# A change to a kernel

A Trainium2 kernel in raw Bass. Each change is traced through the code before it is run; then its result is given, and at the end why.

## The inputs

The reference program's inputs, by name, type and shape:

~~~text
x: float32 [3125, 128]
src: int32 [100000]
dst: int32 [100000]
edge_type_8: int32 [100000]
L0_gnn_weight: float32 [4, 128, 128]
L0_gnn_w_ih: float32 [384, 128]
L0_gnn_w_hh: float32 [384, 128]
L0_gnn_b_ih: float32 [384]
L0_gnn_b_hh: float32 [384]
L1_gnn_W0: float32 [128, 128]
L1_gnn_b0: float32 [128]
L1_gnn_W1: float32 [128, 128]
L1_gnn_b1: float32 [128]
L2_gnn_weight: float32 [8, 128, 128]
L2_gnn_self_weight: float32 [128, 128]
L3_gnn_W_in: float32 [128, 256]
L3_gnn_b_in: float32 [256]
L3_gnn_router_W: float32 [3, 512, 8]
L3_gnn_router_b: float32 [3, 8]
L3_gnn_weak_W: float32 [3, 4, 256, 256]
L3_gnn_weak_b: float32 [3, 4, 256]
L3_gnn_strong_W1: float32 [3, 4, 256, 512]
L3_gnn_strong_b1: float32 [3, 4, 512]
L3_gnn_strong_W2: float32 [3, 4, 512, 256]
L3_gnn_strong_b2: float32 [3, 4, 256]
L3_gnn_conf_W: float32 [3, 256, 1]
L3_gnn_conf_b: float32 [3, 1]
L3_gnn_W_out: float32 [256, 128]
L3_gnn_b_out: float32 [128]
~~~

## The kernel

This version passes the check below. Parts that the changes do not touch are left out, as marked.

~~~python
from contextlib import ExitStack
import numpy as np
import concourse.bass as bass
from concourse import mybir
dt = mybir.dt
F32, F16, BF16, F8 = dt.float32, dt.float16, dt.bfloat16, dt.float8e4
I32, U16, U8 = dt.int32, dt.uint16, dt.uint8
ALU = mybir.AluOpType
ACT = mybir.ActivationFunctionType
AX = mybir.AxisListType
P = 128
BANK = 512
WN = 4
SLOTS = 2
ALIGN = 32
GW = 8
COUNT_MAX = 7
EPS = 1e-5
FIXED = 4096.0
def build_program(nc, x, src, dst, et, g_w, g_ih, g_hh, g_bih, g_bhh, c_w0, c_b0, c_w1, c_b1,
                  r_w, r_self, m_win, m_bin, m_rw, m_rb, m_ww, m_wb, m_w1, m_b1, m_w2, m_b2,
                  m_cw, m_cb, m_wout, m_bout, out):
    N, D = x.shape
    E = src.shape[0]
    NT = -(-N // P)
    NP = NT * P
# ... lines 27 to 37 left out
    CH = [(c, min(BANK, N - c)) for c in range(0, N, BANK)]
    EP = 125
# ... lines 40 to 45 left out
    engines = {"pe": nc.tensor, "dve": nc.vector, "act": nc.scalar, "pool": nc.gpsimd, "sp": nc.sync}
# ... lines 47 to 54 left out
    def need(k, *tokens):
        for t in tokens:
            if t is None:
                continue
            if isinstance(t, list):
                need(k, *t)
                continue
            sem, value = t
            if seen[k].get(sem.name, 0) < value:
                engines[k].wait_ge(sem, value)
                seen[k][sem.name] = value
    slots = {}
    def dma(k, name, out_, in_, **kw):
        if name not in slots:
            slots[name] = [top.enter_context(nc.semaphore(f"dma_{name}")), 0]
        s = slots[name]
        engines[k].dma_start(out_, in_, **kw).then_inc(s[0], 16)
        s[1] += 16
        return s[0], s[1]
    def gather(name, out_, table, idx):
        if name not in slots:
            slots[name] = [top.enter_context(nc.semaphore(f"dma_{name}")), 0]
        s = slots[name]
        nc.gpsimd.indirect_dma_start(out=out_, out_offset=None, in_=table,
                                     in_offset=bass.IndirectOffsetOnAxis(ap=idx, axis=0)).then_inc(s[0], 16)
        s[1] += 16
        return s[0], s[1]
    def V(inst):
        return tick("dve", inst)
    def S(inst):
        return tick("act", inst)
    def G(inst):
        return tick("pool", inst)
    def T(inst):
        return tick("pe", inst)
# ... lines 90 to 92 left out
    def sbuf(ctx, name, shape, dtype):
        made.append(name)
        return ctx.enter_context(nc.sbuf_tensor(f"{name}_{len(made)}", shape, dtype))
    def barrier():
        nc.all_engine_barrier()
    vec, act, pool, pe, sp = nc.vector, nc.scalar, nc.gpsimd, nc.tensor, nc.sync
# ... lines 99 to 105 left out
    invd_row = nc.dram_tensor("invd_row", (N,), F32).ap()
    SUMS = NREL * NP + P
    feat = nc.dram_tensor("features", (NP, D), F32).ap()
    sums = nc.dram_tensor("edge_sums", (SUMS, D), F32).ap()
    degs8 = nc.dram_tensor("type_degrees", (SUMS, D), F32).ap()
# ... lines 111 to 113 left out
    bank = [top.enter_context(nc.psum_tensor(f"bank{i}", [P, BANK], F32)) for i in range(8)]
    A = sbuf(top, "counts", [P, NT, NC], F8)
    ident = sbuf(top, "ident", [P, P], F32)
    ones_bf = sbuf(top, "ones_bf", [P, 1], BF16)
# ... lines 118 to 120 left out
    xn = sbuf(top, "x_nodes", [P, NT, D], F32)
    t_ones = V(vec.memset(ones_f[:], 1.0))
    t_onesb = V(vec.memset(ones_bf[:], 1.0))
    need("pool", t_ones)
    t_ident = G(pool.affine_select(out=ident[:], in_=ones_f[:], compare_op=ALU.is_equal, fill=0.0, base=0,
                                   pattern=[[-1, P]], channel_multiplier=1))
# ... lines 127 to 130 left out
    for i0 in range(0, NT - 1, 4):
        t_x.append(dma("sp", f"x_{i0}", xn[:, i0:i0 + 4, :],
                       x[i0 * P:(i0 + 4) * P, :].rearrange("(i p) f -> p i f", p=P)))
    with scope() as c1:
        thr = sbuf(c1, "thr", [P, WB], F32)
        row = sbuf(c1, "row", [P, WB], I32)
        with scope() as c0:
# ... lines 138 to 140 left out
            ld = [dma("sp", "l" + n, ew[n][:], a.rearrange("(p c) -> p c", p=EP))
# ... lines 142 to 164 left out
            t_lb = dma("sp", "last_in", lastb[:], bass.AP(last_dram.tensor, 0, [[0, P], [1, NLG]]))
# ... lines 166 to 179 left out
        with scope() as c0:
# ... lines 181 to 186 left out
            def v(inst):
                need("dve", V(inst))
# ... lines 189 to 216 left out
            for i in range(3):
                for b in range(WB):
                    for j in range(SLOTS):
# ... lines 220 to 225 left out
                        src_ = bank[k][:, 0:P].rearrange("p (g w) -> p g w", w=GW)
# ... lines 227 to 253 left out
        for g in range(NG):
            q = g % 2
            sc = [scal[:, i, g].rearrange("p j w -> p (j w)")[:, None, :] for i in range(3)]
# ... lines 257 to 269 left out
            for w in range(GW):
# ... lines 271 to 279 left out
                for j in range(SLOTS):
# ... lines 281 to 285 left out
                    t_h = pe.matmul(ho, oh_w[q][:, :, u], oh_c[q][:, :, u], start=(j == 0), stop=(j == SLOTS - 1))
# ... lines 287 to 331 left out
    bank_free = [None] * 8
    scale_tmp = {}
    fast = True
# ... lines 335 to 338 left out
    def sum_all(nm):
        if not fast:
            scatter_sum(nm, sums, [("src", "to_dst")])
    def now(k):
        return done[k], count[k]
    def v(inst):
        t_ = V(inst)
        need("dve", t_)
        return t_
    def s_(inst):
        t_ = S(inst)
        need("act", t_)
# ... lines 351 to 358 stand in the diff
            sq_ = sbuf(c, "ln_sq", [P, NT, D], F32)
            st_ = sbuf(c, "ln_st", [P, 3, NT], F32)
            need("dve", *t_x)
            v(vec.tensor_reduce(st_[:, 0, :], xn[:], axis=AX.X, op=ALU.add))
# ... lines 363 to 380 left out
    def to_feature_rows(ht, hn, width=N):
        toks = []
        for i0 in range(0, NT, 4):
# ... lines 384 to 386 left out
            for i in range(i0, min(i0 + 4, NT)):
                r_ = rows_of(i)
                tt = pe.transpose(bank[k][:, w_:w_ + r_], hn[0:r_, i, :], ident[0:r_, 0:r_])
                w_ += r_
            need("act", T(tt))
# ... lines 392 to 425 stand in the diff
            bank_free[bk] = v(vec.tensor_scalar(h16[0:r_, i0:i0 + n_, :], s3, scale, None, ALU.mult))
            return [bank_free[bk]]
        hi, lo = (h16[0:r_, part, i0:i0 + n_, :] for part in range(2))
        need("act", tok)
        t1_ = S(act.activation(hi, s3, ACT.Copy, scale=scale))
        need("dve", tok, t1_)
        bank_free[bk] = V(vec.scalar_tensor_tensor(lo, s3, scale, hi, ALU.mult, ALU.subtract))
        return [t1_, bank_free[bk]]
# ... lines 434 to 456 left out
    def scatter_sum(nm, target, passes):
# ... lines 458 to 460 left out
        with scope() as c:
# ... lines 462 to 472 left out
            wide_, eq, before, msg, cur, new = (take(P) for _ in range(6))
# ... lines 474 to 488 left out
            need("pool", G(pool.affine_select(out=low[:], in_=ones_f[:], compare_op=ALU.is_gt, fill=0.0, base=0,
                                              pattern=[[-1, P]], channel_multiplier=1)))
            need("pool", G(pool.iota(spare[:], pattern=[[0, 1]], base=NREL * NP, channel_multiplier=1,
                                     allow_small_or_imprecise_dtypes=True)))
            for from_, to_ in passes:
# ... lines 494 to 498 left out
                with nc.Fori(0, ET) as t_:
                    vec.tensor_copy(gi[:], frm[:, bass.ds(t_, 1)]).then_inc(s_dve, 1)
                    vec.tensor_copy(si[:], to[:, bass.ds(t_, 1)]).then_inc(s_dve, 1)
# ... lines 502 to 506 left out
                    pool.indirect_dma_start(out=msg[:], out_offset=None, in_=feat,
                                            in_offset=bass.IndirectOffsetOnAxis(ap=gi[:], axis=0)).then_inc(s_feat, 16)
                    pool.indirect_dma_start(out=cur[:], out_offset=None, in_=target,
                                            in_offset=bass.IndirectOffsetOnAxis(ap=si[:], axis=0)).then_inc(s_sum, 16)
                    pe.wait_ge(s_dve, 4)
                    pe.matmul(bank[0][:, 0:P], wide_[:], ident[:], start=True, stop=True).then_inc(s_pe, 1)
# ... lines 513 to 515 left out
                    vec.tensor_tensor(before[:], eq[:], low[:], ALU.mult).then_inc(s_dve, 1)
                    vec.wait_ge(s_dve, 6)
                    vec.tensor_reduce(rep[:], before[:], axis=AX.X, op=ALU.max).then_inc(s_dve, 1)
                    vec.wait_ge(s_dve, 7)
                    vec.scalar_tensor_tensor(before[:, 0:1], spare[:], sf[:, 0:1], rep[:], ALU.subtract, ALU.mult).then_inc(s_dve, 1)
                    vec.wait_ge(s_dve, 8)
                    vec.tensor_tensor(wi[:], before[:, 0:1], sf[:], ALU.add).then_inc(s_dve, 1)
# ... lines 523 to 527 left out
                    vec.tensor_tensor(new[:], bank[1][:, 0:P], cur[:], ALU.add).then_inc(s_dve, 1)
                    pool.wait_ge(s_dve, 10)
                    pool.indirect_dma_start(out=target, out_offset=bass.IndirectOffsetOnAxis(ap=wi[:], axis=0),
                                            in_=new[:], in_offset=None).then_inc(s_put, 16)
# ... lines 532 to 535 left out
                    pool.dma_reset(range(s_feat.num, s_put.num + 1))
                    for s in loop_sems:
                        pool.sem_clear(s)
# ... lines 539 to 558 stand in the diff
        with scope() as c1:
            nd = sbuf(c1, "nd", [EP, 3, N // EP], F32)
            if fast:
                degs = sbuf(c1, "degs", [1, N], F32)
# ... lines 563 to 586 left out
    def symmetric_steps(ctx):
# ... lines 588 to 592 left out
        for j in range(NT):
# ... lines 594 to 600 left out
            for i0 in range(0, NT, 4):
# ... lines 602 to 604 left out
                for i in range(n_):
                    m = pe.transpose(bank[k][:, i * P:(i + 1) * P], rs[:, (i0 + i) * P:(i0 + i + 1) * P].bitcast(F32), ident[:])
                t_t = T(m)
# ... lines 608 to 613 stand in the diff
        scale_tmp["sym"] = free_cols
        yield
    def step(bg):
        next(bg, None)
    def block_gru():
        with scope() as c:
            hn = sbuf(c, "g_hn", [P, NT, D], F32)
            layer_norm(hn)
            NL = g_w.shape[0]
            h16 = [feature_pair(c, f"g_h16{i}") for i in range(2)]
            ht = sbuf(c, "g_ht", [P, N], F32)
# ... lines 625 to 646 left out
            t_h = split_fixed(h16[0], hn)
            t_ht = to_feature_rows(ht, hn)
# ... lines 649 to 652 left out
            bg = symmetric_steps(c) if fast else iter(())
            BR, BZ, BI, BH, BM, BT = 2, 3, 4, 5, 6, 7
            last_use = {}
            def gate(ci, l, t_agg):
                c_, cw = CH[ci]
                q = ci % 2
                ag, m_, r_, z_, t_, n_ = (buf[b][q][:, 0:cw] for b in ("ag", "m", "r", "z", "t", "n"))
# ... lines 660 to 688 left out
                v(vec.tensor_tensor(t_, t_, z_, ALU.mult))
                last_use[("dve", q)] = t0 = v(vec.tensor_tensor(h_, t_, n_, ALU.add))
                return t0
# ... lines 692 to 717 stand in the diff
    def block_gcn():
        with scope() as c:
            hn = sbuf(c, "c_hn", [P, NT, D], F32)
            layer_norm(hn)
            h16 = feature_pair(c, "c_h16")
# ... lines 723 to 727 left out
            sc = sbuf(c, "c_sc", [P, 4], F32)
            buf = {n_: [sbuf(c, f"c_{n_}{i}", [P, BANK], F32) for i in range(2)] for n_ in ("ag", "t", "o")}
            ld = [dma("sp", "c_w0", w01[0][:], c_w0), dma("sp", "c_w1", w01[1][:], c_w1),
                  dma("act", "c_b0", b01[:, 0:1], c_b0.rearrange("(p a) -> p a", a=1)),
                  dma("act", "c_b1", b01[:, 1:2], c_b1.rearrange("(p a) -> p a", a=1)),
                  dma("sp", "c_dinv", dinv[:], bass.AP(dinv_row.tensor, 0, [[0, P], [1, N]]))]
            t_h = split_fixed(h16, hn)
            for k in ("pe", "act", "dve"):
# ... lines 736 to 745 stand in the diff
                need("act", t_agg[ci], use.get(("ag", q)), use.get(("t", q)))
                bank_free[q] = t0 = S(act.activation(ag, bank[q][:, 0:cw], ACT.Copy, scale=1.0 / FIXED))
                need("pe", t0, bank_free[2 + q])
                use[("ag", q)] = t0 = T(pe.matmul(bank[2 + q][:, 0:cw], w01[0][:], ag, start=True, stop=True))
                need("act", t0)
                bank_free[2 + q] = t0 = S(act.activation(t_, bank[2 + q][:, 0:cw], ACT.Identity, bias=b01[:, 0:1]))
                need("dve", t0)
                use[("t", q)] = v(vec.tensor_tensor(y_, t_, dinv[:, c_:c_ + cw], ALU.mult))
                v(vec.tensor_reduce(mx[:, ci:ci + 1], y_, axis=AX.X, op=ALU.max, apply_absolute_value=True))
# ... lines 755 to 775 stand in the diff
                bank_free[q] = v(vec.scalar_tensor_tensor(ag, bank[q][:, 0:cw], sc[:, 2:3], yt[:, c_:c_ + cw],
                                                          ALU.mult, ALU.add))
                t0 = v(vec.tensor_tensor(ag, ag, dinv[:, c_:c_ + cw], ALU.mult))
                need("pe", t0, bank_free[2 + q])
                use[("ag", q)] = t0 = T(pe.matmul(bank[2 + q][:, 0:cw], w01[1][:], ag, start=True, stop=True))
# ... lines 781 to 791 stand in the diff
            h16 = feature_pair(c, "r_h16")
# ... lines 793 to 904 stand in the diff
        KB = H // P
        NWK, NSG = m_ww.shape[1], m_w1.shape[1]
        NE = NWK + NSG
        FB = m_w1.shape[3] // P
        with scope() as c:
            h2 = sbuf(c, "m_h", [P, NT, H], F32)
            bcast = sbuf(c, "m_bias", [P, NE * H], F32)
            agg = sbuf(c, "m_agg", [P, KB, BANK], F32)
            hT = sbuf(c, "m_hT", [P, KB, BANK], F32)
# ... lines 914 to 919 stand in the diff
            t_prio = G(pool.iota(prio[:], pattern=[[-1, NE]], base=NE, channel_multiplier=0,
                                 allow_small_or_imprecise_dtypes=True))
            t_wo = [dma("act", "m_wo", wout[:], m_wout.rearrange("(k p) o -> p k o", p=P)),
                    dma("act", "m_bo", bout[:], bass.AP(m_bout.tensor, m_bout.offset, [[0, P], [1, D]]))]
            with scope() as c0:
# ... lines 925 to 931 left out
                ld = [dma("act", "m_win", win[:], m_win),
# ... lines 933 to 936 left out
                for i0 in range(0, NT, 4):
# ... lines 938 to 945 left out
                    for k in range(n_):
                        b_ = (i0 + k) % 6
# ... lines 948 to 953 left out
            with scope() as c0:
                h16 = feature_pair(c0, "m_h16", H)
# ... lines 956 to 966 left out
                invd = sbuf(c0, "m_invd", [P, BANK], F32)
# ... lines 968 to 972 left out
                for l in range(NLAY):
                    ld_r = [dma("act", "m_rw", rw[:, :, 0:NE], m_rw[l].rearrange("(k p) e -> p k e", p=P)),
                            dma("act", "m_cw", rw[:, 0:KB, NE:NE + 1], m_cw[l].rearrange("(k p) e -> p k e", p=P), allow_slow_non_contiguous=True),
                            dma("act", "m_rb", rb[:, 0:NE], bass.AP(m_rb.tensor, m_rb.offset + l * NE, [[0, P], [1, NE]])),
                            dma("act", "m_cb", rb[:, NE:NE + 1], bass.AP(m_cb.tensor, m_cb.offset + l, [[0, P], [1, 1]]))]
                    ld_w1 = [dma("sp", f"m_w1{e}", w1[:, e], m_w1[l, e].rearrange("(k p) f -> p k f", p=P)) for e in range(NSG)]
                    ld_b1 = dma("act", "m_b1", b1[:], m_b1[l].rearrange("e (k p) -> p (e k)", p=P), allow_slow_non_contiguous=True)
                    ld_w2 = [dma("sp", f"m_w2{e}", w2[:, e], m_w2[l, e].rearrange("(k p) h -> p k h", p=P)) for e in range(NSG)]
# ... lines 981 to 987 stand in the diff
                    t0 = v(vec.tensor_reduce(sc[0:1, 1:2], bank[6][0:1, 0:P], axis=AX.X, op=ALU.max))
                    need("pe", t0)
                    t0 = T(pe.matmul(bank[7][:, 0:1], ones_f[0:1, :], sc[0:1, 1:2], start=True, stop=True))
# ... lines 991 to 995 left out
                    t_h = []
                    if not fast:
                        t_h = [v(vec.tensor_scalar(h16, h2[:], sc[:, 1:2], None, ALU.mult))]
# ... lines 999 to 1004 left out
                    use = {}
                    t_route = {}
                    t_agg = {}
                    def edges(ci):
# ... lines 1009 to 1015 stand in the diff
                                need("pe", t_h[i // 5])
                                for part in range(2):
                                    m = pe.matmul(bank[kb][:, 0:cw], h16[:, part, i, kb * P:(kb + 1) * P],
# ... lines 1019 to 1043 stand in the diff
                                lhs = (hT if kk < KB else agg)[:, kk % KB, k * P:k * P + r_]
# ... lines 1045 to 1051 stand in the diff
                        l_ = lg[0:R_, 0:n_, 0:NE]
                        v(vec.tensor_tensor(lg_, bank[2][0:R_, 0:n_ * (NE + 1)].rearrange("p (t e) -> p t e", e=NE + 1),
                                            rb[0:R_, None, :].to_broadcast([R_, n_, NE + 1]), ALU.add))
                        bank_free[2] = now("dve")
# ... lines 1056 to 1077 left out
                        g_ = gates[ci % 2][0:R_, 0:n_, :]
# ... lines 1079 to 1084 left out
                    def hidden(ci, e):
                        c_, cw = CH[ci]
                        need("pe", ld_w1[e])
                        need("act", ld_b1)
                        for f in range(FB):
                            b_ = 4 + n_sh[0] % 2
                            s_i = n_sh[0] % NSH
                            n_sh[0] += 1
                            need("pe", bank_free[b_])
                            for kb in range(KB):
                                m = pe.matmul(bank[b_][:, 0:cw], w1[:, e, kb, f * P:(f + 1) * P], agg[:, kb, 0:cw],
                                              start=(kb == 0), stop=(kb == KB - 1))
                            t0 = use["agg"] = T(m)
                            need("act", t0, use.get(("sh", s_i)))
                            bank_free[b_] = t0 = S(act.activation(sh[s_i][:, 0:cw], bank[b_][:, 0:cw], ACT.Relu,
                                                                  bias=b1[:, e * FB + f:e * FB + f + 1]))
                            blk[(e, f)] = (s_i, t0)
# ... lines 1102 to 1108 stand in the diff
                            for f in range(FB):
                                s_i, t0 = blk[(e, f)]
                                need("pe", t0)
                                m = pe.matmul(bank[b_][0:r_, 0:H], sh[s_i][:, k * P:k * P + r_], w2[:, e, f, :],
                                              start=(f == 0), stop=(f == FB - 1))
                            t0 = T(m)
                            for f in range(FB):
                                use[("sh", blk[(e, f)][0])] = t0
                            q = k % 2
                            ge = NWK + e
                            need("dve", t0, t_route[ci])
                            bank_free[b_] = v(vec.tensor_tensor(tmp[q][0:r_, :], bank[b_][0:r_, 0:H],
                                                                bcast[0:r_, ge * H:(ge + 1) * H], ALU.add))
                            use[("g", ci % 2)] = v(vec.scalar_tensor_tensor(
                                h2[0:r_, i, :], tmp[q][0:r_, :], gates[ci % 2][0:r_, k, ge:ge + 1], h2[0:r_, i, :],
# ... lines 1124 to 1130 stand in the diff
                                need("pe", bank_free[b_])
                                for kb in range(KB):
                                    m = pe.matmul(bank[b_][0:r_, :], agg[:, kb, k * P:k * P + r_],
                                                  ww[:, kb, pr * BANK:(pr + 1) * BANK], start=(kb == 0), stop=(kb == KB - 1))
# ... lines 1135 to 1138 left out
                                for x_ in range(BANK // H):
                                    e = pr * (BANK // H) + x_
                                    w_ = wtmp[0:r_, x_ * H:(x_ + 1) * H]
                                    v(vec.tensor_scalar(w_, w_, 0.0, gates[ci % 2][0:r_, k, e:e + 1], ALU.max, ALU.mult))
                                    use[("g", ci % 2)] = v(vec.tensor_tensor(h2[0:r_, i, :], h2[0:r_, i, :], w_, ALU.add))
                    block_sums = [sums, degs8]
                    if not fast:
# ... lines 1146 to 1161 stand in the diff
                xr = xn
                t_x = dma("sp", "unpark", xr[:].rearrange("p i f -> p (i f)"), xpark)
                need("dve", t_x, *t_wo)
                need("pe", *t_wo)
                out_full, out_tail = node_rows(out)
# ... lines 1167 to 1173 stand in the diff
                        for i, k in ts:
                            m = pe.transpose(bank[b_][:, k * P:(k + 1) * P], h2[:, i, kb * P:(kb + 1) * P], ident[:])
                        wd_ = len(ts) * P
# ... lines 1177 to 1179 left out
                    for i, k in ts:
                        r_ = rows_of(i)
                        b_ = 4 + i % 2
# ... lines 1183 to 1191 left out
                    i0, n_ = ts[0][0], len(ts)
# ... lines 1193 to 1217 left out
    with nc.Else():
        count.update(at_branch)
        for n_, s in slots.items():
# ... lines 1221 to 1225 left out
        fast = False
# ... lines 1227 to 1246 left out
~~~

## The check

Each version is built for the chip and then run in the instruction-level simulator with its race detector on. The run must end, and the outputs must be finite and agree with the reference within bounds. A version can fail by a data race, a semaphore race, a deadlock, NaN or inf, wrong values, a read of memory that it has not written, or a refusal by the build. The simulator fills memory that was never written with NaN and refuses most reads of bytes that still belong to an earlier tile.

## Change 1, to the kernel above

~~~diff
--- before.py
+++ after.py
@@ -351,8 +351,8 @@
         return t_
     def rows_of(i):
         return P if i < NT - 1 else TAIL
-    def tiles_of(ci):
-        c, cw = CH[ci]
+    def tiles_of(ch):
+        c, cw = ch
         return [(c // P + k, k) for k in range(-(-cw // P))]
     def layer_norm(hn):
         with scope() as c:
@@ -392,34 +392,39 @@
             bank_free[k] = S(act.activation(ht[:, i0 * P:i0 * P + w_], bank[k][:, 0:w_], ACT.Copy))
             toks.append(bank_free[k])
         return toks[-1]
-    def sum_edges(bk, h16, ci, tok):
+    def sum_edges(bk, h16, ch, tok, before=None, aside=None):
         if not fast:
-            return load_sums(bk, sums, 0, ci)
-        c, cw = CH[ci]
-        need("pe", bank_free[bk], tok)
+            need("pe", *tok.values())
+            return load_sums(bk, sums, 0, ch)
+        c, cw = ch
+        need("pe", bank_free[bk])
         for i in range(NT):
+            if before and i in before:
+                before[i]()
+            need("pe", tok[i])
+            if aside is not None and i % 3 == 2 and cw == BANK:
+                step(aside)
             for part in range(2):
                 m = pe.matmul(bank[bk][:, 0:cw], h16[:, part, i, :], A[:, i, c:c + cw],
                               start=(i == 0 and part == 0), stop=(i == NT - 1 and part == 1))
         return T(m)
-    def node_tiles_to_bank(bk, src_, ci):
-        c, cw = CH[ci]
+    def node_tiles_to_bank(bk, src_, ch):
         need("pe", bank_free[bk])
-        for i, k in tiles_of(ci):
+        for i, k in tiles_of(ch):
             r_ = rows_of(i)
             m = pe.transpose(bank[bk][0:r_, k * P:k * P + P], src_[:, k * P:k * P + r_], ident[:])
         return T(m)
-    def chunk_rows(ci):
-        ts = tiles_of(ci)
-        return rows_of(ts[-1][0]) if len(ts) == 1 else P, ts[0][0], len(ts)
-    def add_to_x(bk, ci, tok):
-        r_, i0, n_ = chunk_rows(ci)
+    def chunk_rows(ch):
+        ts = tiles_of(ch)
+        return rows_of(ts[-1][0]), ts[0][0], len(ts)
+    def add_to_x(bk, ch, tok):
+        r_, i0, n_ = chunk_rows(ch)
         need("dve", tok)
         o = xn[0:r_, i0:i0 + n_, :]
         bank_free[bk] = V(vec.tensor_tensor(o, o, bank[bk][0:r_, 0:n_ * P].rearrange("p (i f) -> p i f", f=D), ALU.add))
         return bank_free[bk]
-    def split_from_bank(bk, h16, ci, tok, scale):
-        r_, i0, n_ = chunk_rows(ci)
+    def split_from_bank(bk, h16, ch, tok, scale):
+        r_, i0, n_ = chunk_rows(ch)
         s3 = bank[bk][0:r_, 0:n_ * P].rearrange("p (i f) -> p i f", f=D)
         if not fast:
             need("dve", tok)
@@ -539,20 +544,19 @@
                     barrier()
             barrier()
     chunk_buf = {}
-    def load_sums(bk, table, r0, ci):
+    def load_sums(bk, table, r0, ch, at_col=0):
         buf_ = chunk_buf["buf"]
-        c_, cw = CH[ci]
         need("sp", chunk_buf.get("free"))
-        R_, i0, n_ = chunk_rows(ci)
+        R_, i0, n_ = chunk_rows(ch)
         a = r0 + i0 * P
         if n_ > 1:
             t0 = dma("sp", "z_chunk", buf_[:, 0:n_, :], table[a:a + n_ * P, :].rearrange("(i p) f -> p i f", p=P))
         else:
             t0 = dma("sp", "z_chunk", buf_[0:R_, 0, :], table[a:a + R_, :])
         need("pe", t0, bank_free[bk])
-        for i, k in tiles_of(ci):
+        for i, k in tiles_of(ch):
             r_ = rows_of(i)
-            m = pe.transpose(bank[bk][:, k * P:k * P + r_], buf_[0:r_, k, :], ident[0:r_, 0:r_])
+            m = pe.transpose(bank[bk][:, at_col + k * P:at_col + k * P + r_], buf_[0:r_, k, :], ident[0:r_, 0:r_])
         chunk_buf["free"] = T(m)
         return chunk_buf["free"]
     def degrees():
@@ -608,6 +612,7 @@
                 need("dve", t_t)
                 o = cs[:, i0:i0 + n_, :].rearrange("p i n -> p (i n)").bitcast(U16)
                 bank_free[k] = V(vec.tensor_tensor(o, o, bank[k][:, 0:n_ * P].bitcast(U16), ALU.add))
+                yield
             free_rows = t_t
             need("sp", bank_free[k])
             free_cols = dma("sp", "sym_o", sdv[:, :, j * P:(j + 1) * P], cs[:])
@@ -692,26 +697,36 @@
             def finish(ci, l, t_new, toks):
                 need("pe", t_new)
                 c_, cw = CH[ci]
-                t0 = node_tiles_to_bank(BT, ht[:, c_:c_ + cw], ci)
+                t0 = node_tiles_to_bank(BT, ht[:, c_:c_ + cw], CH[ci])
                 if l == NL - 1:
-                    add_to_x(BT, ci, t0)
+                    add_to_x(BT, CH[ci], t0)
                 else:
-                    toks += split_from_bank(BT, h16[(l + 1) % 2], ci, t0, FIXED)
+                    t0 = split_from_bank(BT, h16[(l + 1) % 2], CH[ci], t0, FIXED)
+                    toks.update({i: t0 for i, _ in tiles_of(CH[ci])})
+            tok = {i: t_h for i in range(NT)}
+            LC = len(CH) - 1
             for l in range(NL):
-                toks = []
-                cur = h16[l % 2]
-                sum_all(cur)
-                t_agg = {0: sum_edges(0, cur, 0, t_h)}
+                toks = {}
                 new = {}
+                cur, nxt = h16[l % 2], h16[(l + 1) % 2]
+                if l == 0 or not fast:
+                    sum_all(cur)
+                    t_agg = {0: sum_edges(0, cur, CH[0], tok, aside=bg)}
                 for ci in range(len(CH)):
-                    if ci + 1 < len(CH):
-                        t_agg[ci + 1] = sum_edges((ci + 1) % 2, cur, ci + 1, t_h)
+                    if ci < LC:
+                        t_agg[ci + 1] = sum_edges((ci + 1) % 2, cur, CH[ci + 1], tok, aside=bg)
                     new[ci] = gate(ci, l, t_agg[ci])
-                    if ci:
+                    if 0 < ci < LC:
                         finish(ci - 1, l, new[ci - 1], toks)
                     step(bg)
-                finish(len(CH) - 1, l, new[len(CH) - 1], toks)
-                t_h = toks
+                last_two = [lambda c=c: finish(c, l, new[c], toks) for c in (LC - 1, LC)]
+                if fast and l < NL - 1:
+                    t_agg = {0: sum_edges(0, nxt, CH[0], toks, aside=bg, before={
+                        tiles_of(CH[LC - 1])[0][0]: last_two[0], tiles_of(CH[LC])[0][0]: last_two[1]})}
+                else:
+                    last_two[0]()
+                    last_two[1]()
+                tok = toks
             for _ in bg:
                 pass
             barrier()
@@ -736,10 +751,11 @@
                 need(k, *ld)
             use = {}
             sum_all(h16)
-            t_agg = {0: sum_edges(0, h16, 0, t_h)}
+            tok = {i: t_h for i in range(NT)}
+            t_agg = {0: sum_edges(0, h16, CH[0], tok)}
             for ci, (c_, cw) in enumerate(CH):
                 if ci + 1 < len(CH):
-                    t_agg[ci + 1] = sum_edges((ci + 1) % 2, h16, ci + 1, t_h)
+                    t_agg[ci + 1] = sum_edges((ci + 1) % 2, h16, CH[ci + 1], tok)
                 q = ci % 2
                 ag, t_ = buf["ag"][q][:, 0:cw], buf["t"][q][:, 0:cw]
                 y_ = yt[:, c_:c_ + cw]
@@ -755,21 +771,22 @@
             v(vec.tensor_reduce(sc[:, 0:1], mx[:], axis=AX.X, op=ALU.max))
             power_scale(sc[:, 0:1], sc[:, 1:2], sc[:, 2:3], sc[:, 3:4])
             t_h = [(done["pe"], count["pe"])]
-            toks = []
+            toks = {}
             for ci, (c_, cw) in enumerate(CH):
                 q = ci % 2
                 t_ = buf["t"][q][:, 0:cw]
                 need("dve", use.get(("tr", q)))
                 t0 = v(vec.tensor_scalar(t_, yt[:, c_:c_ + cw], sc[:, 1:2], None, ALU.mult))
                 need("pe", t0)
-                t0 = use[("tr", q)] = node_tiles_to_bank(6 + q, t_, ci)
+                t0 = use[("tr", q)] = node_tiles_to_bank(6 + q, t_, CH[ci])
                 need("act", t_h)
-                toks += split_from_bank(6 + q, h16, ci, t0, 1.0)
+                t0 = split_from_bank(6 + q, h16, CH[ci], t0, 1.0)
+                toks.update({i: t0 for i, _ in tiles_of(CH[ci])})
             sum_all(h16)
-            t_agg = {0: sum_edges(0, h16, 0, toks)}
+            t_agg = {0: sum_edges(0, h16, CH[0], toks)}
             for ci, (c_, cw) in enumerate(CH):
                 if ci + 1 < len(CH):
-                    t_agg[ci + 1] = sum_edges((ci + 1) % 2, h16, ci + 1, toks)
+                    t_agg[ci + 1] = sum_edges((ci + 1) % 2, h16, CH[ci + 1], toks)
                 q = ci % 2
                 ag, o_ = buf["ag"][q][:, 0:cw], buf["o"][q][:, 0:cw]
                 need("dve", t_agg[ci], use.get(("ag", q)))
@@ -781,11 +798,14 @@
                 need("act", t0, use.get(("o", q)))
                 bank_free[2 + q] = t0 = S(act.activation(o_, bank[2 + q][:, 0:cw], ACT.Identity, bias=b01[:, 1:2]))
                 need("pe", t0)
-                use[("o", q)] = t0 = node_tiles_to_bank(6 + q, o_, ci)
-                add_to_x(6 + q, ci, t0)
+                use[("o", q)] = t0 = node_tiles_to_bank(6 + q, o_, CH[ci])
+                add_to_x(6 + q, CH[ci], t0)
             barrier()
     def block_relations():
         PT = 5
+        RW = BANK // 2
+        RING = 3
+        CR = [(c, min(RW, N - c)) for c in range(0, N, RW)]
         with scope() as c:
             hn = sbuf(c, "r_hn", [P, NT, D], F32)
             layer_norm(hn)
@@ -793,112 +813,147 @@
             ht = sbuf(c, "r_ht", [P, N], F32)
             wr = sbuf(c, "r_w", [P, NREL, D], F32)
             ws = sbuf(c, "r_ws", [P, D], F32)
-            sel = sbuf(c, "r_sel", [P, 4, P], F32)
-            ones32 = sbuf(c, "r_ones", [P, 32], BF16)
-            wd = [sbuf(c, f"r_wd{i}", [P, PT, BANK], I32) for i in range(2)]
-            f8 = [sbuf(c, f"r_f8{i}", [P, PT, 4 * BANK], F8) for i in range(2)]
-            acc = sbuf(c, "r_acc", [P, 2, BANK], I32)
-            accb = sbuf(c, "r_accb", [P, 2, 4 * BANK], BF16)
-            rd = sbuf(c, "r_rd", [P, BANK], F32)
-            bc = [sbuf(c, f"r_bc{i}", [P, BANK], F32) for i in range(2)]
-            ags = [sbuf(c, f"r_ags{i}", [P, BANK], F32) for i in range(2)]
-            ot = sbuf(c, "r_ot", [P, BANK], F32)
+            wd = [sbuf(c, f"r_wd{i}", [P, PT, RW], I32) for i in range(RING)]
+            f8 = [sbuf(c, f"r_f8{i}", [P, PT, 4 * RW], F8) for i in range(RING)]
+            acc = [sbuf(c, f"r_acc{i}", [P, 2, RW], I32) for i in range(2)]
+            accb = sbuf(c, "r_accb", [P, 2, 4 * RW], BF16)
+            dg = sbuf(c, "r_dg", [P, 2, 4], F32)
+            ags = sbuf(c, "r_ags", [P, 4, RW], F32)
             ld = [dma("sp", "r_wr", wr[:], r_w.rearrange("r i o -> i r o")), dma("sp", "r_ws", ws[:], r_self)]
-            v(vec.memset(ones32[:], 1.0))
-            need("pool", G(pool.memset(sel[:], 0.0)))
-            need("pe", G(pool.affine_select(out=sel[:], in_=sel[:], compare_op=ALU.not_equal, fill=1.0, base=0,
-                                            pattern=[[-32, 4], [0, P]], channel_multiplier=1)))
             t_h = split_fixed(h16, hn)
             t_ht = to_feature_rows(ht, hn)
-            need("pe", t_h, t_ht, now("dve"), *ld)
+            need("pe", t_h, t_ht, t_onesb, now("dve"), *ld)
             if not fast:
                 both = [("src", "to_type_dst"), ("dst", "to_type_src")]
                 scatter_sum(None, degs8, both)
                 scatter_sum(h16, sums, both)
             sdv = sd.rearrange("(i p) n -> p i n", p=P)
-            BD, BO, BX = 4, 6, 7
+            BD, BW, BS = 4, (5, 6), 7
             use = {}
             n_piece = 0
             need("sp", scale_tmp.get("sym"))
-            acc_free = accb_free = rd_free = ot_free = None
-            def relation(ci, h, k, t_sum):
-                q, cw = k % 2, CH[ci][1]
-                need("dve", t_sum, use.get(("ags", q)))
-                bank_free[k] = use[("bc", q)] = t0 = v(vec.scalar_tensor_tensor(
-                    ags[q][:, 0:cw], bank[k][:, 0:cw], 1.0 / FIXED, bc[q][:, 0:cw], ALU.mult, ALU.mult))
-                need("pe", t0)
-                if h == 0 and k == 0:
-                    need("pe", bank_free[BO])
-                use[("ags", q)] = T(pe.matmul(bank[BO][:, 0:cw], wr[:, 2 * k + h, :], ags[q][:, 0:cw],
-                                              start=(h == 0 and k == 0), stop=False))
-            for ci, (c_, cw) in enumerate(CH):
+            later = []
+            def finish_unit(ch, h, t_mm, t_acc, pair, q):
+                c_, cw = ch
+                ts = tiles_of(ch)
+                if fast:
+                    need("act", t_mm, use.get("ags"))
+                    for b in range(2):
+                        bank_free[pair[b]] = t_ags = S(act.activation(
+                            ags[:, 2 * b:2 * b + 2, 0:cw],
+                            bank[pair[b]][:, 0:2 * cw].rearrange("p (k n) -> p k n", k=2), ACT.Copy, scale=1.0 / FIXED))
+                    need("dve", t_acc, use.get("accb"))
+                    use[("acc", q)] = t0 = v(vec.tensor_copy(accb[:, :, 0:4 * cw], acc[q][:, :, 0:cw].bitcast(U8)))
+                    yield
+                    need("pe", t0, bank_free[BD])
+                    for i, t in ts:
+                        r_ = rows_of(i)
+                        for k in range(4):
+                            for g_ in range(2):
+                                m = pe.matmul(bank[BD][0:r_, 4 * t + k:4 * t + k + 1],
+                                              accb[:, g_, 0:4 * cw].rearrange("p (n k) -> p n k", k=4)[:, t * P:t * P + r_, k],
+                                              ones_bf[:, 0:1], start=(g_ == 0), stop=(g_ == 1))
+                    use["accb"] = t0 = T(m)
+                    need("dve", t0, use.get("dg"))
+                    r_, _, n_ = chunk_rows(ch)
+                    bank_free[BD] = v(vec.tensor_scalar(dg[0:r_, 0:n_, :], bank[BD][0:r_, 0:4 * n_].rearrange(
+                        "p (t k) -> p t k", k=4), 1.0, None, ALU.max))
+                else:
+                    need("act", use.get("ags"))
+                    for k in range(4):
+                        t0 = load_sums(pair[k // 2], sums, (2 * k + h) * NP, ch, at_col=(k % 2) * cw)
+                        need("act", t0)
+                        bank_free[pair[k // 2]] = t_ags = S(act.activation(
+                            ags[:, k, 0:cw], bank[pair[k // 2]][:, (k % 2) * cw:(k % 2 + 1) * cw], ACT.Copy, scale=1.0 / FIXED))
+                    need("sp", use.get("dg"))
+                    for i, t in ts:
+                        r_ = rows_of(i)
+                        for k in range(4):
+                            row_ = (2 * k + h) * NP + i * P
+                            need("dve", dma("sp", "r_dg", dg[0:r_, t, k:k + 1], degs8[row_:row_ + r_, 0:1],
+                                            allow_slow_non_contiguous=True))
+                            need("sp", (slots["r_dg"][0], slots["r_dg"][1]))
+                    r_, _, n_ = chunk_rows(ch)
+                    v(vec.tensor_scalar(dg[0:r_, 0:n_, :], dg[0:r_, 0:n_, :], 1.0, None, ALU.max))
+                v(vec.reciprocal(dg[0:r_, 0:n_, :], dg[0:r_, 0:n_, :]))
+                yield
+                need("pe", t_ags)
+                for i, t in ts:
+                    r_ = rows_of(i)
+                    b_ = BW[t]
+                    need("pe", bank_free[b_])
+                    for k in range(4):
+                        m = pe.matmul(bank[b_][0:r_, k * D:(k + 1) * D], ags[:, k, t * P:t * P + r_], wr[:, 2 * k + h, :],
+                                      start=True, stop=True)
+                    use["ags"] = t0 = T(m)
+                    need("dve", t0)
+                    for k in range(4):
+                        use["dg"] = bank_free[b_] = v(vec.scalar_tensor_tensor(
+                            xn[0:r_, i, :], bank[b_][0:r_, k * D:(k + 1) * D], dg[0:r_, t, k:k + 1], xn[0:r_, i, :],
+                            ALU.mult, ALU.add))
+                    yield
+                if h == 0:
+                    need("pe", bank_free[BS])
+                    for i, t in ts:
+                        r_ = rows_of(i)
+                        m = pe.matmul(bank[BS][0:r_, t * D:(t + 1) * D], ht[:, c_ + t * P:c_ + t * P + r_], ws[:],
+                                      start=True, stop=True)
+                    t0 = T(m)
+                    need("dve", t0)
+                    for i, t in ts:
+                        r_ = rows_of(i)
+                        bank_free[BS] = v(vec.tensor_tensor(xn[0:r_, i, :], xn[0:r_, i, :], bank[BS][0:r_, t * D:(t + 1) * D], ALU.add))
+                yield
+            unit = 0
+            tail = iter(())
+            for ch in CR:
+                c_, cw = ch
                 for h in range(2):
+                    pair = (0, 1) if unit % 2 == 0 else (2, 3)
+                    qa = unit % 2
+                    unit += 1
                     if not fast:
-                        for k in range(4):
-                            q = k % 2
-                            t0 = load_sums(7, degs8, (2 * k + h) * NP, ci)
-                            need("dve", t0, use.get(("bc", q)))
-                            bank_free[7] = v(vec.tensor_scalar(bc[q][:, 0:cw], bank[7][:, 0:cw], 1.0, None, ALU.max))
-                            v(vec.reciprocal(bc[q][:, 0:cw], bc[q][:, 0:cw]))
-                            relation(ci, h, k, load_sums(k, sums, (2 * k + h) * NP, ci))
+                        for _ in finish_unit(ch, h, None, None, pair, qa):
+                            pass
                         continue
-                    need("pool", acc_free)
-                    need("pool", G(pool.memset(acc[:], 0)))
-                    for k in range(4):
-                        need("pe", bank_free[k])
+                    need("pool", use.get(("acc", qa)))
+                    need("pool", G(pool.memset(acc[qa][:], 0)))
+                    need("pe", bank_free[pair[0]], bank_free[pair[1]])
                     for p0 in range(0, NT, PT):
-                        q = n_piece % 2
+                        q = n_piece % RING
                         n_piece += 1
                         need("sp", use.get(("wd", q)))
                         t0 = dma("sp", f"r_wd{q}", wd[q][:, :, 0:cw], sdv[:, p0:p0 + PT, c_:c_ + cw])
                         need("dve", t0)
                         t0 = v(vec.tensor_scalar(wd[q][:, :, 0:cw], wd[q][:, :, 0:cw], 4 * h, 0x0F0F0F0F,
                                                  ALU.logical_shift_right, ALU.bitwise_and))
-                        need("dve", use.get(("f8", q)))
-                        t1_ = v(vec.tensor_copy(f8[q][:, :, 0:4 * cw], wd[q][:, :, 0:cw].bitcast(U8), saturate=False))
+                        if p0 == 3 * PT:
+                            need("act", t0, use.get(("f8", q)))
+                            t1_ = S(act.activation(f8[q][:, :, 0:4 * cw], wd[q][:, :, 0:cw].bitcast(U8), ACT.Copy, saturate=False))
+                        else:
+                            need("dve", use.get(("f8", q)))
+                            t1_ = V(vec.tensor_copy(f8[q][:, :, 0:4 * cw], wd[q][:, :, 0:cw].bitcast(U8), saturate=False))
                         need("pool", t0)
                         for i in range(PT):
                             g_ = 0 if p0 + i < 13 else 1
-                            t_p = G(pool.tensor_tensor(acc[:, g_, 0:cw], acc[:, g_, 0:cw], wd[q][:, i, 0:cw], ALU.add))
+                            t_p = G(pool.tensor_tensor(acc[qa][:, g_, 0:cw], acc[qa][:, g_, 0:cw], wd[q][:, i, 0:cw], ALU.add))
                             need("pool", t_p)
                         use[("wd", q)] = [t_p, t1_]
                         need("pe", t1_)
                         for i in range(PT):
                             for part in range(2):
-                                for k in range(4):
-                                    m = pe.matmul(bank[k][:, 0:cw], h16[:, part, p0 + i, :],
-                                                  f8[q][:, i, 0:4 * cw].rearrange("p (n k) -> p n k", k=4)[:, :, k],
+                                f_ = f8[q][:, i, 0:4 * cw].rearrange("p (n k) -> p k n", k=4)
+                                for b in range(2):
+                                    m = pe.matmul(bank[pair[b]][:, 0:2 * cw], h16[:, part, p0 + i, :], f_[:, 2 * b:2 * b + 2, :],
                                                   start=(p0 + i == 0 and part == 0),
                                                   stop=(p0 + i == NT - 1 and part == 1))
                         use[("f8", q)] = t_mm = T(m)
-                    need("dve", t_p, accb_free)
-                    acc_free = v(vec.tensor_copy(accb[:, :, 0:4 * cw], acc[:, :, 0:cw].bitcast(U8)))
-                    need("pe", acc_free, bank_free[BD])
-                    for k in range(4):
-                        for g_ in range(2):
-                            m = pe.matmul(bank[BD][32 * k:32 * k + 32, 0:cw], ones32[:],
-                                          accb[:, g_, 0:4 * cw].rearrange("p (n k) -> p n k", k=4)[:, :, k],
-                                          start=(g_ == 0), stop=(g_ == 1))
-                    accb_free = t0 = T(m)
-                    need("dve", t0, rd_free)
-                    bank_free[BD] = v(vec.tensor_scalar(rd[:, 0:cw], bank[BD][:, 0:cw], 1.0, None, ALU.max))
-                    t0 = v(vec.reciprocal(rd[:, 0:cw], rd[:, 0:cw]))
-                    need("pe", t0)
-                    for k in range(4):
-                        q = k % 2
-                        bb_ = (5, 7)[q]
-                        need("pe", bank_free[bb_])
-                        rd_free = t0 = T(pe.matmul(bank[bb_][:, 0:cw], sel[:, k, :], rd[:, 0:cw], start=True, stop=True))
-                        need("act", t0, use.get(("bc", q)))
-                        bank_free[bb_] = t0 = S(act.activation(bc[q][:, 0:cw], bank[bb_][:, 0:cw], ACT.Copy))
-                        need("dve", t0)
-                        relation(ci, h, k, t_mm)
-                t0 = T(pe.matmul(bank[BO][:, 0:cw], ws[:], ht[:, c_:c_ + cw], start=False, stop=True))
-                need("act", t0, ot_free)
-                bank_free[BO] = t0 = S(act.activation(ot[:, 0:cw], bank[BO][:, 0:cw], ACT.Copy))
-                need("pe", t0)
-                ot_free = t0 = node_tiles_to_bank(BX, ot[:, 0:cw], ci)
-                add_to_x(BX, ci, t0)
+                        next(tail, None)
+                    for _ in tail:
+                        pass
+                    tail = finish_unit(ch, h, t_mm, t_p, pair, qa)
+            for _ in tail:
+                pass
             barrier()
     def block_experts():
         NLAY, H = m_rw.shape[0], m_win.shape[1]
@@ -914,6 +969,7 @@
             rw = sbuf(c, "m_rw", [P, 2 * KB, NE + 1], F32)
             rb = sbuf(c, "m_rb", [P, NE + 1], F32)
             sc = sbuf(c, "m_sc", [P, 4], F32)
+            hmax = sbuf(c, "m_hmax", [P, len(CH)], F32)
             wout = sbuf(c, "m_wo", [P, KB, D], F32)
             bout = sbuf(c, "m_bo", [P, D], F32)
             prio = sbuf(c, "m_prio", [P, NE], F32)
@@ -981,7 +1037,10 @@
                     ld_ww = [dma("sp", f"m_ww{e}", ww[:, :, e * H:(e + 1) * H], m_ww[l, e].rearrange("(k p) h -> p k h", p=P)) for e in range(NWK)]
                     ld_bb = [dma("act", "m_wb", bcast[:, 0:NWK * H], bass.AP(m_wb.tensor, m_wb.offset + l * NWK * H, [[0, P], [1, NWK * H]])),
                              dma("act", "m_b2", bcast[:, NWK * H:NE * H], bass.AP(m_b2.tensor, m_b2.offset + l * NSG * H, [[0, P], [1, NSG * H]]))]
-                    v(vec.tensor_reduce(sc[:, 0:1], h2[:], axis=AX.XY, op=ALU.max, apply_absolute_value=True))
+                    if l == 0:
+                        v(vec.tensor_reduce(sc[:, 0:1], h2[:], axis=AX.XY, op=ALU.max, apply_absolute_value=True))
+                    else:
+                        v(vec.tensor_reduce(sc[:, 0:1], hmax[:], axis=AX.X, op=ALU.max))
                     need("pe", now("dve"), bank_free[6], bank_free[7])
                     t0 = T(pe.transpose(bank[6][0:1, 0:P], sc[:, 0:1], ident[:]))
                     need("dve", t0)
@@ -1009,7 +1068,7 @@
                         c_, cw = CH[ci]
                         for kb in range(KB):
                             if not fast:
-                                t_agg[(ci, kb)] = load_sums(kb, block_sums[kb], 0, ci)
+                                t_agg[(ci, kb)] = load_sums(kb, block_sums[kb], 0, CH[ci])
                                 continue
                             need("pe", bank_free[kb])
                             for i in range(NT):
@@ -1019,25 +1078,29 @@
                                                   A[:, i, c_:c_ + cw], start=(i == 0 and part == 0),
                                                   stop=(i == NT - 1 and part == 1))
                             t_agg[(ci, kb)] = T(m)
-                    def front(ci):
+                    def turn(ci):
                         c_, cw = CH[ci]
-                        ts = tiles_of(ci)
+                        ts = tiles_of(CH[ci])
                         for kb in range(KB):
                             b_ = 2 + kb
-                            need("pe", bank_free[b_], now("dve"))
+                            need("pe", bank_free[b_])
                             for i, k in ts:
                                 m = pe.transpose(bank[b_][:, k * P:(k + 1) * P], h2[:, i, kb * P:(kb + 1) * P], ident[:])
                             need("act", T(m), use.get("hT"))
                             wd_ = len(ts) * P
-                            bank_free[b_] = t_hT = S(act.activation(hT[:, kb, 0:wd_], bank[b_][:, 0:wd_], ACT.Copy))
+                            bank_free[b_] = use["t_hT"] = S(act.activation(hT[:, kb, 0:wd_], bank[b_][:, 0:wd_], ACT.Copy))
                         need("sp", use.get("invd"))
-                        t0 = dma("sp", "invd", invd[:, 0:cw], bass.AP(invd_row.tensor, c_, [[0, P], [1, cw]]))
-                        need("dve", t0, use.get("agg"))
+                        use["t_invd"] = dma("sp", "invd", invd[:, 0:cw], bass.AP(invd_row.tensor, c_, [[0, P], [1, cw]]))
+                    def mean(ci):
+                        c_, cw = CH[ci]
+                        need("dve", use["t_invd"], use.get("agg"))
                         for kb in range(KB):
                             need("dve", t_agg[(ci, kb)])
                             bank_free[kb] = use["invd"] = v(vec.scalar_tensor_tensor(
                                 agg[:, kb, 0:cw], bank[kb][:, 0:cw], sc[:, 2:3], invd[:, 0:cw], ALU.mult, ALU.mult))
-                        need("pe", use["invd"], t_hT, bank_free[2], *ld_r)
+                    def route(ci):
+                        ts = tiles_of(CH[ci])
+                        need("pe", use["invd"], use["t_hT"], bank_free[2], *ld_r)
                         for i, k in ts:
                             r_ = rows_of(i)
                             for kk in range(2 * KB):
@@ -1045,7 +1108,7 @@
                                 m = pe.matmul(bank[2][0:r_, k * (NE + 1):(k + 1) * (NE + 1)], lhs, rw[:, kk, :],
                                               start=(kk == 0), stop=(kk == 2 * KB - 1))
                         use["hT"] = t0 = T(m)
-                        R_, _, n_ = chunk_rows(ci)
+                        R_, _, n_ = chunk_rows(CH[ci])
                         need("dve", t0, *ld_r)
                         need("dve", t_prio)
                         lg_ = lg[0:R_, 0:n_, :]
@@ -1102,7 +1165,7 @@
                     def strong(ci, e):
                         need("pe", ld_w2[e])
                         need("dve", *ld_bb)
-                        for i, k in tiles_of(ci):
+                        for i, k in tiles_of(CH[ci]):
                             r_ = rows_of(i)
                             b_ = 6 + k % 2
                             need("pe", bank_free[b_])
@@ -1124,7 +1187,9 @@
                                 ALU.mult, ALU.add))
                     def weak(ci):
                         need("pe", *ld_ww)
-                        for i, k in tiles_of(ci):
+                        need("dve", *ld_bb)
+                        need("dve", t_route[ci])
+                        for i, k in tiles_of(CH[ci]):
                             r_ = rows_of(i)
                             for pr in range(NWK * H // BANK):
                                 b_ = 2 + pr % 2
@@ -1146,16 +1211,27 @@
                         for kb in range(KB):
                             scatter_sum(h16[:, :, kb * P:(kb + 1) * P], block_sums[kb], [("src", "to_dst")])
                     edges(0)
+                    turn(0)
+                    mean(0)
                     for ci in range(len(CH)):
-                        front(ci)
+                        more = ci + 1 < len(CH)
+                        route(ci)
                         hidden(ci, 0)
-                        if ci + 1 < len(CH):
+                        if more:
                             edges(ci + 1)
-                        for e in range(NSG):
-                            if e + 1 < NSG:
-                                hidden(ci, e + 1)
-                            strong(ci, e)
+                            turn(ci + 1)
                         weak(ci)
+                        for e in range(1, NSG):
+                            hidden(ci, e)
+                            if e < NSG - 1:
+                                strong(ci, e - 1)
+                        if more:
+                            mean(ci + 1)
+                        strong(ci, NSG - 2)
+                        strong(ci, NSG - 1)
+                        i0, n_ = tiles_of(CH[ci])[0][0], len(tiles_of(CH[ci]))
+                        v(vec.tensor_reduce(hmax[:, ci:ci + 1], h2[:, i0:i0 + n_, :], axis=AX.XY, op=ALU.max,
+                                            apply_absolute_value=True))
                     barrier()
                 barrier()
             with scope() as c0:
@@ -1167,7 +1243,7 @@
                 t_o = []
                 hf = {}
                 for ci in range(len(CH)):
-                    ts = tiles_of(ci)
+                    ts = tiles_of(CH[ci])
                     for kb in range(KB):
                         b_ = 2 + kb
                         need("pe", bank_free[b_])
~~~

### Trace

1. Hunks in order.
- `tiles_of`, `chunk_rows`, `sum_edges`, `node_tiles_to_bank`, `add_to_x`, `split_from_bank`, `load_sums` take a `(c, cw)` pair instead of an index; `chunk_rows` loses its `else P`.
- `sum_edges` waits per tile (`tok[i]`), runs `before[i]` callbacks and steps a background generator. `load_sums` gains `at_col`.
- `symmetric_steps` yields inside its inner loop.
- GRU: the last two `finish` calls are deferred into the next layer's first edge sum (bank 0, bank 7, both `h16`).
- GCN: token dicts.
- Relations: 256-wide chunks, bank pairs (0,1)/(2,3), rings of three `wd`/`f8`, two `acc`, one `ags`, `dg`; banks 4, 5, 6, 7; a generator `finish_unit`; one ACT conversion.
- Experts: `hmax`; `front` split into `turn`, `mean`, `route`; new order.

2. Sizes. `range(0, NT - 1, 4)` loads four full tiles each trip, so NT-1 must be a multiple of 4. `sdv[:, p0:p0 + PT, ...]` with PT=5 needs NT divisible by 5. `p0 == 3 * PT` and the split at 13 fit NT=25. With N a multiple of 125 in (3072, 3200], N=3125 and TAIL=53. `CH` then has 7 entries, six of 512 and one of 53; `CR` has twelve of 256 and one of 53.

3. Does `return rows_of(ts[-1][0]), ...` cut partitions in a multi-tile chunk? It would do so if a chunk of several tiles ended with tile 24. Chunk 6 of `CH` starts at 3072 and holds tile 24 alone; chunk 12 of `CR` also starts at 3072. Every multi-tile chunk ends on a full tile, so the value is 128 there and 53 for the last. Closed by the sizes.

4. GRU tokens. LC=6. `if 0 < ci < LC` runs `finish` for chunks 0 to 4, so `toks` holds tiles 0 to 19. `before` has keys 20 and 24. At i=20 `finish(5)` fills tiles 20 to 23, and at i=24 `finish(6)` fills 24, each ahead of `need("pe", tok[i])`. No key is missing. The lambdas bind `c=c` and run within the same `l`.

5. GRU banks. Chunk 6 used bank 0 (6 % 2), and the next layer's chunk 0 also uses bank 0. `need("pe", bank_free[bk])` comes after gate 6 was issued, whose reader set it. The callbacks transpose into bank 7 while bank 0 has an open group. The Trainium skill's PSUM page says `first_mm` clears bits only in the bank written, so bank 0 keeps its partial sum. Does `step(aside)` touch the open bank? The bank choice in `symmetric_steps` is left out. The old loop already stepped while bank `(ci + 1) % 2` held an unread sum with a stale `bank_free`; over successive chunks that covers banks 0 and 1, so its bank cannot be either without spoiling the passing version. The other banks are between uses outside `gate` and `finish`.

6. GRU `h16[(l+1) % 2]` overwrite. Its readers are layer l-1 matmuls. `split_from_bank` waits on the `BT` transposes, issued later on PE. The skill's TensorE page states that matmuls complete in program order, so those reads are over. Deferred `finish` reads `ht` chunks 5 and 6. Gate 0 of the next layer writes chunk 0; chunks 5 and 6 are rewritten only after later PE work. Closed.

7. Non-fast path: `need("pe", *tok.values())` accepts tuples and nested lists through `need`. Both last finishes run directly. Closed.

8. Relations, space: old buffers for this part total 67648 bytes a partition; the new ones total 15360+15360+4096+4096+32+4096 = 43040. It shrinks.

9. Relations, ring by hand. Unit 0 uses pair (0,1), `acc[0]`, pieces 0 to 4 in slots 0,1,2,0,1. Piece 3 (p0=15) converts on ACT after `need("act", t0, use.get(("f8", q)))`. Slot reuse by SP waits `[t_p, t1_]`, which covers Pool and whichever converter read `wd`. An `f8` rewrite waits `t_mm`; PE had waited on the earlier converter, so ACT-to-DVE rewrites are ordered through PE. Unit 1 uses pair (2,3) and runs unit 0's tail; unit 2 starts only after `for _ in tail`, so `bank_free[0]`, `bank_free[1]` and `use[("acc", 0)]` are set. Closed.

10. Tail by segments. Five `next` calls reach: ags/accb copies; degrees and reciprocal; tile 0; tile 1; the self term. The final unit drains in the last `for _ in tail` loop. `ags` is rewritten after `use["ags"]`, the last tile's PE token; PE waits `t_ags`, the second of two ACT copies on a FIFO engine. `accb` waits `use["accb"]`. Closed.

11. Operands. Each moving operand `f_[:, 2 * b:2 * b + 2, :]` gives 2*256=512 columns, exactly one bank, written to `bank[...][:, 0:2 * cw]`; the last is 106. The degree matmuls write single columns `4 * t + k`, each group finished before the next `start`; cleared bits leave earlier data intact. Stationary `[128, r_]` against `ones_bf` `[128, 1]` is bf16 by bf16. `ones_bf` is ordered by `t_onesb`. The DVE update reads one PSUM input and `xn` in SBUF, within the one-PSUM-input rule. Whether the builder of `act.activation` accepts `saturate=False` is not shown. The values 0 to 15 are exact in fp8.

12. Values: row scaling by `dg` after the weight product equals column scaling before it. Byte k lands in pair k//2, half k%2, hence `ags[:, k]`, and `wr[:, 2 * k + h]` matches. The self term is `ht` transposed times `ws`, added once at h==0. All accumulates into `xn` go through `v`, which waits on itself.

13. Non-fast relations: each `load_sums` waits `bank_free` after the ACT copy of the former half. Each `r_dg` DMA is awaited by DVE and SP, so its semaphore never has two in flight. All rows and tiles used by `dg` are loaded. Previously every feature partition was divided by its own transposed column of `degs8`; reading column 0 assumes equal columns. The writer of that table is left out, but a count per node replicated over features is what the old division required.

14. Experts, order for ci: route, hidden 0, edges and turn for ci+1, weak, remaining hidden with strong 0 and strong 1 between them, mean, two strongs. Is `agg` overwritten early by `mean(ci + 1)`? It waits `use["agg"]`, set by `hidden(ci, NSG-1)`, issued after `weak` and `route`; PE order covers them. `hT` waits `use["hT"]` from `route(ci)`. `invd` waits `use["invd"]` from `mean(ci)`. Banks 0/1 stay unread from `edges` to `mean`; hidden uses 4/5, strong 6/7, weak 2/3. Closed.

15. `sh` ring: before hidden e, strong e-2 has been issued, so at most two blocks live, as in the old order. `weak` gains the waits for `ld_bb` and `t_route` that earlier came from `strong`. `turn` loses `now("dve")`; it reads `h2` tiles of chunk ci+1, unwritten in this layer, and the layer's `need("pe", now("dve"), ...)` plus the end barrier cover older writes. `hmax` has 7 columns, all written after the chunk's last update and before layer 1 reads them.

16. No fault is met. The riskiest new access is the early `mean(ci + 1)` write into `agg`, closed by `need("dve", use["t_invd"], use.get("agg"))`. The remaining doubts are the builder's view of `saturate` on ACT and a matmul with a 3-D moving operand. The forecast is that the version passes.

Verdict before the run: it passes the check (chance of passing: 77 in 100).

### Result

The version passed the check.

## Why change 1 passed

A near version failed with a data race:

~~~text
RaceCondition: Single-core race (core 0)
READ(m_bias_107) without proper synchronization with prior op WRITE(m_bias_107) that updates dma_m_wb to 16, but this READ only waited on dma_m_wb >= 0. The prior op is SDMA packets on HWDGE queue of Activation (qActDynamicHW) engines 0,1,2,3,4,5,6,7,8,9,10,11,12,13,14,15 (#19 on engine 0).
Prior Instruction I-19651 : ACT DMACopy out=[dt.float32@m_bias_107_set:[[2048, 128], [1, 1024]]] in=[dt.float32@in_L3_gnn_weak_b_set:[[0, 128], [1, 1024]]] queue=qActDynamicHW mode=Copy oob_is_err=True cce_op=AluOpType.bypass single_packet=False ant_dge_precooked=True  update:S[dma_m_wb]+=16
[cut]
~~~

From that version to this one:

~~~diff
--- before.py
+++ after.py
@@ -1188,4 +1188,6 @@
                     def weak(ci):
                         need("pe", *ld_ww)
+                        need("dve", *ld_bb)
+                        need("dve", t_route[ci])
                         for i, k in tiles_of(CH[ci]):
                             r_ = rows_of(i)
~~~

The easiest place to break was the reordered expert loop. Before the change, `weak(ci)` ran after every `strong(ci, e)`, and `strong` issued `need("dve", *ld_bb)`, so the DVE queue had already waited for both halves of `bcast`. Now `weak(ci)` runs ahead of the first `strong`, so the waits for `ld_bb` come too late for it. The added lines are `need("dve", *ld_bb)` and `need("dve", t_route[ci])` at the head of `weak`; the first puts them back.

The near version differs only by these two lines. Its message names a READ of `m_bias_107` that had waited only for `dma_m_wb >= 0`, against an ACT DMA of 1024 columns per partition that raises `dma_m_wb` to 16. That is the `"m_wb"` load into `bcast[:, 0:NWK * H]`, the first entry of `ld_bb`. The message's reading instruction is cut and the bias add in `weak` is left out, so that this add is the reader is likely. No run isolates the `t_route[ci]` wait.

The rule comes from the message: a read must be synchronized with the DMA's write, as a wait for the DMA's increment does. The Trainium skill's DMA page agrees that only the full 16 means all data landed. `mean(ci + 1)`, another early access, waits on `use.get("agg")`.

On a chip. No chip run of this version is shown, and a pass in the simulator leaves that open.

The trace in hindsight. The forecast was right. Step 15 decided it: "`weak` gains the waits for `ld_bb` and `t_route` that earlier came from `strong`". Step 16 ranked the `agg` write as riskiest, whereas the near run failed at `m_bias`.

Step 2 recounts correctly: 3125 is the only multiple of 125 in (3072, 3200], so N=3125 and TAIL=53 follow from its conditions, and the last chunk holds tile 24 alone. The byte totals 67648 and 43040 recount correctly.

Step 5 rested on left-out lines, the bank choice in `symmetric_steps` and the reader in `gate`; step 13 on the left-out writer of `degs8`. The pass settles that the build accepts `saturate=False` on the ACT conversion and the 3-D moving operand.

To carry over. When a change moves one consumer ahead of another on the same engine, check which DMA and compute waits the first consumer had inherited from the second, and that it now issues them itself.
